# A change to a kernel

A Trainium2 kernel in Tile for eight cores. Each change is traced through the code before it is run; then its result is given, and at the end why.

## The inputs

From the reference program:

~~~python
kernel_name = 'mk_decoder_postln_d1_seqx_r4_e13aba'
~~~

The reference program's inputs, by name, type and shape, before any split over the cores:

~~~text
x: bfloat16 [32, 112, 256]
ctx_1024: bfloat16 [32, 375, 256]
L0_attn_Wq: bfloat16 [256, 256]
L0_attn_bq: bfloat16 [256]
L0_attn_Wk: bfloat16 [256, 256]
L0_attn_bk: bfloat16 [256]
L0_attn_Wv: bfloat16 [256, 256]
L0_attn_bv: bfloat16 [256]
L0_attn_Wo: bfloat16 [256, 256]
L0_attn_bo: bfloat16 [256]
L0_xattn_Wq: bfloat16 [256, 256]
L0_xattn_bq: bfloat16 [256]
L0_xattn_Wk: bfloat16 [256, 256]
L0_xattn_bk: bfloat16 [256]
L0_xattn_Wv: bfloat16 [256, 256]
L0_xattn_bv: bfloat16 [256]
L0_xattn_Wo: bfloat16 [256, 256]
L0_xattn_bo: bfloat16 [256]
L0_ffn_w_gate: bfloat16 [768, 256]
L0_ffn_w_up: bfloat16 [768, 256]
L0_ffn_w_down: bfloat16 [256, 768]
~~~

## The kernel

This version passes the check below. Parts that the changes do not touch are left out, as marked.

~~~python
import numpy as np
import ml_dtypes
from concourse import mybir
import concourse.bass as bass
F32 = mybir.dt.float32
BF = mybir.dt.bfloat16
I16 = mybir.dt.int16
AF = mybir.ActivationFunctionType
OP = mybir.AluOpType
AX = mybir.AxisListType
GROUPS = [list(range(8))]
ALL8 = ("core_a", "core_b", "hbm")
NB, L, S, D, H, DI = 4, 112, 375, 256, 16, 768
ST = 3
SP = S // ST
QMAX = 32767.0
SAFE = 1e20
def input_shard_spec():
    return {
        "x": (ALL8, None, None),
        "ctx_1024": (ALL8, None, None),
        "L0_ffn_w_gate": (ALL8, None),
        "L0_ffn_w_up": (ALL8, None),
        "L0_ffn_w_down": (None, ALL8),
    }
# ... lines 26 to 37 left out
    mask = np.stack([par == 0, par == 1], 1).astype(np.float32)
    ident = np.eye(128, dtype=np.float32)
    ia = np.zeros((128, L), np.float32)
    ia[:L] = np.eye(L)
    ia[L] = 1.0
# ... lines 43 to 45 left out
ZFOLD = ["PDP", "DPD", "PDP", "PDX"]
ORDER = """
# ... lines 48 to 63 left out
x2T3:A
"""
class Plan:
    def __init__(self):
        self.tasks = {}
    def add(self, name, eng, dur, fn, **_):
        assert name not in self.tasks
        self.tasks[name] = (eng if isinstance(eng, str) else next(iter(eng)), fn)
    def emit(self, again=None):
        done = set()
        for word in ORDER.split():
            name, _, e = word.partition(":")
            eng, fn = self.tasks[name]
            done.add(name)
            if again:
                fn = again(name, fn)
                if fn is None:
                    continue
            fn({"A": "ACT", "D": "DVE", "P": "POOL", "": eng}[e])
        assert done == set(self.tasks)
def kernel(tc, ins, outs):
    nc = tc.nc
    out = outs[0]
    g = lambda n: ins[n][tuple(slice(None) for _ in ins[n].shape)]
    c1_np, c2_np = _consts()
    c1_d = nc.inline_tensor(c1_np, name="c1_tab")
    c2_d = nc.inline_tensor(c2_np, name="c2_tab")
    w_loc = nc.dram_tensor("ffn_gu_loc", [128, 384], BF)
    w_all = nc.dram_tensor("ffn_gu_all", [8, 128, 384], BF)
    d_loc = nc.dram_tensor("ffn_d_loc", [96, 256], BF)
    d_all = nc.dram_tensor("ffn_d_all", [8, 96, 256], BF)
    from contextlib import ExitStack
    with ExitStack() as es:
        cp = es.enter_context(tc.tile_pool(name="cp", bufs=1))
        wk = es.enter_context(tc.tile_pool(name="wk", bufs=2))
        sm = es.enter_context(tc.tile_pool(name="sm", bufs=8))
        as_ = ExitStack()
        ap = as_.enter_context(tc.tile_pool(name="ap", bufs=1))
        aw = as_.enter_context(tc.tile_pool(name="aw", bufs=2))
        U32 = mybir.dt.uint32
        junk = ap.tile([128, 512], BF, name="junk")
        nc.vector.memset(junk[:].bitcast(U32), 0)
        wpad = ap.tile([128, 2, 2, H, 32], BF, name="wpad")
        nc.gpsimd.memset(wpad[:].rearrange("p a k h e -> p (a k h) e")[:, :, 16:32].bitcast(U32), 0)
        bqrow = ap.tile([1, H, 32], BF, name="bqrow")
        nc.vector.memset(bqrow[:], 1.0)
        vs = ap.tile([L, NB, H, 17], BF, name="vs")
        nc.gpsimd.memset(vs[:].rearrange("p b h d -> p (b h) d")[:, :, 16:17], 1.0)
        vcd = ap.tile([SP, NB, ST, 8, 3, 16], BF, name="vcd")
        nc.gpsimd.memset(vcd[:].rearrange("p b t a c d -> p (b t a) c d")[:, :, 1].bitcast(U32), 0)
        neghalf = cp.tile([128, 1], F32, name="neghalf")
        nc.gpsimd.memset(neghalf[:], -0.5)
        fw = ap.tile([128, 704], BF, name="fw")
        nc.gpsimd.memset(fw[:].bitcast(U32), 0)
        xs = cp.tile([L + 1, NB, D], BF, name="xs")
        nc.sync.dma_start(out=xs[:L], in_=g("x").rearrange("b p c -> p b c"))
        identb_t = cp.tile([128, 128], BF, name="identb")
        nc.scalar.dma_start(out=identb_t[:], in_=c1_d[:])
        identb = identb_t[:]
        def wload(eng, name):
            t = cp.tile([128, 2, D], BF, name="w_" + name)
            eng.dma_start(out=t[:], in_=g(name).rearrange("(k p) n -> p k n", p=128))
            return t
# ... lines 127 to 129 left out
        c2 = cp.tile([128, 4 * L + L + 2], BF, name="c2")
        nc.sync.dma_start(out=c2[:], in_=c2_d[:])
        kb = c2[:, 0:4 * L].rearrange("p (m j) -> p m j", m=4)
        ia = c2[:, 4 * L:5 * L]
        mask = c2[:, 5 * L:5 * L + 2]
        wv_s = wload(nc.sync, "L0_attn_Wv")
        ctxs = ap.tile([SP, NB, ST, D], BF, name="ctxs")
        def ctx_load(b):
            nc.sync.dma_start(out=ctxs[:, b], in_=g("ctx_1024")[b].rearrange("(p t) c -> p t c", t=ST))
        ctx_load(0)
        wk_c = wload(nc.sync, "L0_xattn_Wk")
        brow = cp.tile([128, 2, D], BF, name="brow")
        nc.gpsimd.dma_start(out=brow[:, 0], in_=g("L0_attn_bv").partition_broadcast(128))
        wv_c = wload(nc.sync, "L0_xattn_Wv")
        wo_s = wload(nc.sync, "L0_attn_Wo")
        bcol16 = cp.tile([128, 2], BF, name="bcol16")
# ... lines 146 to 148 left out
        wq_c = wload(nc.sync, "L0_xattn_Wq")
        ctx_load(1)
        ctx_load(2)
        wo_c = wload(nc.sync, "L0_xattn_Wo")
        ctx_load(3)
        x1 = cp.tile([L + 1, NB, D], BF, name="x1")
# ... lines 155 to 158 left out
        identf_t = cp.tile([128, 128], F32, name="identf")
        nc.gpsimd.tensor_copy(identf_t[:], identb)
        identf = identf_t[:]
        bqp = cp.tile([128, 4], F32, name="bqp")
        bcol = cp.tile([128, 2], F32, name="bcol")
        xT = ap.tile([128, 2, NB * L], BF, name="xT")
        ctxT = ap.tile([128, 2, NB, ST, SP], BF, name="ctxT")
        qT = ap.tile([128, 4, NB * L], BF, name="qT")
        kT = ap.tile([128, 4, NB * L], BF, name="kT")
        kcT = ap.tile([128, 2, NB, ST, SP], BF, name="kcT")
        vc = ap.tile([SP, NB, ST, D], BF, name="vc")
        rzs = ap.tile([L, NB, H], F32, name="rzs")
        zc = ap.tile([SP, NB, ST, 2, 4, 2], F32, name="zc")
        rzc = ap.tile([SP, NB, ST, H], F32, name="rzc")
        guard = cp.tile([128, 8], F32, name="guard")
        nc.gpsimd.memset(guard[:], 0.0)
        ones_g = cp.tile([128, 1], F32, name="ones_g")
        nc.gpsimd.memset(ones_g[:], 1.0)
        gsum = cp.tile([1, 1], F32, name="gsum")
        safe = cp.tile([1, 1], mybir.dt.int32, name="safe")
        x2 = cp.tile([L, NB, D], F32, name="x2")
        x2m = cp.tile([L, NB], F32, name="x2m")
        x2T = cp.tile([128, 2, NB * L], F32, name="x2T")
        wg = cp.tile([128, 4, 8, 96], BF, name="wg")
        wd = cp.tile([128, 6, D], BF, name="wd")
        ps1 = ExitStack()
        pmm = ps1.enter_context(tc.tile_pool(name="pmm", bufs=4, space=bass.MemoryType.PSUM))
        psc = ps1.enter_context(tc.tile_pool(name="psc", bufs=2, space=bass.MemoryType.PSUM))
        def mm_tile(shape, dt=F32):
            return pmm.tile(shape, dt, name="mm", tag="mm")
        def warm(n, src, pool_tile):
            for _ in range(n):
                nc.tensor.matmul(pool_tile[:, :512], src[:, 0:128], src[:, 0:512], start=True, stop=True)
        ones_c = cp.tile([1, 1], BF, name="ones_c")
        nc.vector.memset(ones_c[:], 1.0)
        dummy = cp.tile([1, 1], F32, name="dummy")
        nc.scalar.activation(dummy[:], ones_c[:], AF.Exp)
        PLAN = Plan()
        add = PLAN.add
        P_ = {}
        W_ = {}
        def mm(tok, shape, dt=F32):
            P_[tok] = mm_tile(shape, dt)
            return P_[tok]
        def copy(e, dst, src_):
            if e == "ACT":
                nc.scalar.copy(dst, src_)
            else:
                nc.vector.tensor_copy(dst, src_)
        mmul = nc.tensor.matmul
        def t_warm(e):
            warm(5, junk, mm("warm", [128, 512]))
# ... lines 211 to 213 left out
        def f(e):
            p = mm("bqc", [128, 4])
            for m in range(4):
                mmul(p[:, m:m + 1], bqrow[:, m * 4:(m + 1) * 4].rearrange("p h e -> p (h e)"), ones_c[:], start=True, stop=True)
# ... lines 218 to 220 left out
            def f(e, k=k):
                tp = mm(f"xt{k}", [128, NB * L], BF)
                for b in range(NB):
                    nc.tensor.transpose(tp[:, b * L:(b + 1) * L], xs[:L, b, k * 128:(k + 1) * 128], identb[:L, :L])
# ... lines 225 to 227 left out
            add(f"wpad{i}", "DVE", 202, lambda e, i=i, w=w: nc.vector.tensor_copy(wpad[:, i, :, :, 0:16], w[:].rearrange("p k (h d) -> p k h d", h=H)), at=3700)
        add("bcol", "DVE", 70, lambda e: nc.vector.tensor_copy(bcol[:], bcol16[:]), at=6000)
        for m in range(4):
            for i, nm in enumerate("qk"):
                def f(e, m=m, i=i, nm=nm):
                    p = mm(f"p{nm}{m}", [128, NB, L])
                    for k in range(2):
                        mmul(p[:].rearrange("p b j -> p (b j)"), wpad[:, i, k].rearrange("p h e -> p (h e)")[:, m * 128:(m + 1) * 128], xT[:, k], start=k == 0, stop=k == 1)
                add(f"p{nm}{m}", "PE", 380, f, deps=["xT0", "xT1", f"wpad{i}"], alloc=("mm", f"p{nm}{m}"), at=5150)
            add(f"qT{m}", "ACT", 518, lambda e, m=m: nc.scalar.activation(qT[:, m], P_[f"pq{m}"][:].rearrange("p b j -> p (b j)"), AF.Identity, bias=bqp[:, m:m + 1], scale=1.0), deps=["bqp"], uses=[f"pq{m}"])
            add(f"kT{m}", "DVE", 535, lambda e, m=m: nc.vector.tensor_tensor(kT[:, m].rearrange("p (b j) -> p b j", b=NB), P_[f"pk{m}"][:], kb[:, m].unsqueeze(1).to_broadcast([128, NB, L]), OP.add), uses=[f"pk{m}"])
        def vsl(t, h):
            v = t.rearrange("p a c d -> p a (c d)")
            return v[:, h // 2, 16 * (h % 2):16 * (h % 2) + 32]
        sp16 = lambda a: a.rearrange("p (h d) -> p h d", h=H)
        sp4 = lambda a: a.rearrange("p (a c d) -> p a c d", a=8, c=2)
        def add_ln(pre, py_tok, b, dst, deps_dst):
            def f1(e):
                W_[pre + "st"] = sm.tile([L, 6], F32, name="st")
                nc.vector.bn_stats(W_[pre + "st"][:], P_[py_tok][:])
            def f2(e):
                W_[pre + "ag"] = sm.tile([L, 2], F32, name="ag")
                nc.vector.bn_aggr(W_[pre + "ag"][:], W_[pre + "st"][:])
            def f3(e):
                W_[pre + "ve"] = sm.tile([L, 1], F32, name="ve")
                nc.vector.tensor_scalar(W_[pre + "ve"][:], W_[pre + "ag"][:, 1:2], 1e-5, None, OP.add)
            def f4(e):
                W_[pre + "rs"] = sm.tile([L, 1], F32, name="rs")
                nc.gpsimd.tensor_tensor(W_[pre + "rs"][:], W_[pre + "ve"][:], neghalf[:L], OP.pow)
            def f5(e):
                nc.vector.tensor_scalar(dst, P_[py_tok][:], W_[pre + "ag"][:, 0:1], W_[pre + "rs"][:], OP.subtract, OP.mult)
# ... lines 259 to 263 left out
        e_s, e_c, qc = {}, {}, {}
        last_pool = [None]
        for b in range(NB):
            bs = slice(b * L, (b + 1) * L)
            def f(e, b=b, bs=bs):
                pv = mm(f"pv{b}", [L, D])
                for k in range(2):
                    mmul(pv[:], xT[:, k, bs], wv_s[:, k], start=k == 0, stop=k == 1)
            add(f"pv{b}", "PE", 220, f, deps=["xT0", "xT1"], alloc=("mm", f"pv{b}"), at=6500)
            add(f"vs{b}", "DVE", 335, lambda e, b=b: nc.vector.tensor_tensor(vs[:, b, :, 0:16], sp16(P_[f"pv{b}"][:]), sp16(brow[:L, 0]), OP.add), uses=[f"pv{b}"], at=6500)
            for gp in range(2):
                def f(e, b=b, gp=gp, bs=bs):
                    sp = psc.tile([128, 2, 512], F32, name="sc", tag="sc")
                    P_[f"ss{b}{gp}"] = sp
                    for m in range(4):
                        for gg in range(2):
                            r = 32 * (gp * 2 + gg)
                            mmul(sp[:L, gg, m * L:(m + 1) * L], kT[r:r + 32, m, bs], qT[r:r + 32, m, bs], start=True, stop=True)
                def fe(e, b=b, gp=gp):
                    if b not in e_s:
                        e_s[b] = ap.tile([L, 4, 4, L], BF, name=f"e_s{b}")
                    nc.scalar.activation(e_s[b][:, gp * 2:gp * 2 + 2].rearrange("p g m q -> p g (m q)"), P_[f"ss{b}{gp}"][:L, :, :4 * L], AF.Exp, scale=0.25)
                add(f"ss{b}{gp}", "PE", 240, f, mode="r32", deps=[f"qT{m}" for m in range(4)] + [f"kT{m}" for m in range(4)], alloc=("sc", f"ss{b}{gp}"))
                add(f"se{b}{gp}", "ACT", 798, fe, uses=[f"ss{b}{gp}"])
            def f(e, b=b):
                uz = mm(f"uz{b}", [L, H, 17])
                for h in range(H):
                    mmul(uz[:, h], e_s[b][:, h % 4, h // 4], vs[:, b, h], start=True, stop=True)
            add(f"uz{b}", "PE", 1000, f, deps=[f"se{b}0", f"se{b}1", f"vs{b}"], alloc=("mm", f"uz{b}"))
            add(f"rs{b}", "DVE", 169, lambda e, b=b: nc.vector.reciprocal(rzs[:, b], P_[f"uz{b}"][:, :, 16]), uses=[f"uz{b}"])
            def f(e, b=b):
                W_[f"an{b}"] = aw.tile([L, H, 16], BF, name="an", bufs=4)
                nc.vector.tensor_tensor(W_[f"an{b}"][:], P_[f"uz{b}"][:, :, 0:16], rzs[:, b].unsqueeze(2).to_broadcast([L, H, 16]), OP.mult)
            add(f"an{b}", "DVE", 330, f, deps=[f"rs{b}"], uses=[f"uz{b}"])
            def f(e, b=b):
                t = sm.tile([L, H], F32, name="gt")
                nc.vector.scalar_tensor_tensor(t[:], P_[f"uz{b}"][:, :, 16], 1.0, rzs[:, b], OP.mult, OP.add, accum_out=guard[:L, b:b + 1])
            add(f"gs{b}", "DVE", 90, f, deps=[f"rs{b}"], uses=[f"uz{b}"])
            def f(e, b=b):
                tp = mm(f"at_{b}", [128, 2, L], BF)
                an = W_[f"an{b}"][:].rearrange("p h d -> p (h d)")
                for k in range(2):
                    nc.tensor.transpose(tp[:, k], an[:, k * 128:(k + 1) * 128], identb[:L, :L])
            add(f"at_{b}", "PE", 110, f, deps=[f"an{b}"], alloc=("mm", f"at_{b}"))
            def f(e, b=b):
                W_[f"at{b}"] = aw.tile([128, 2, L], BF, name="at", bufs=4)
                copy(e, W_[f"at{b}"][:], P_[f"at_{b}"][:])
            add(f"at{b}", {"DVE": 181, "ACT": 260}, 0, f, uses=[f"at_{b}"])
            def f(e, b=b):
                py = mm(f"py{b}", [L, D])
                for k in range(2):
                    mmul(py[:], W_[f"at{b}"][:, k], wo_s[:, k], start=k == 0, stop=False)
                mmul(py[:], ia[:L + 1], xs[:, b], start=False, stop=True)
            add(f"py{b}", "PE", 330, f, deps=[f"at{b}"], alloc=("mm", f"py{b}"))
            add_ln(f"s{b}", f"py{b}", b, x1[:L, b], [])
            def f(e, b=b):
                tp = mm(f"x1t{b}", [128, 2, L], BF)
                for k in range(2):
                    nc.tensor.transpose(tp[:, k], x1[:L, b, k * 128:(k + 1) * 128], identb[:L, :L])
            add(f"x1t{b}", "PE", 110, f, deps=[f"s{b}ln"], alloc=("mm", f"x1t{b}"))
            def f(e, b=b):
                W_[f"x1T{b}"] = aw.tile([128, 2, L], BF, name="x1T", bufs=4)
                copy(e, W_[f"x1T{b}"][:], P_[f"x1t{b}"][:])
            add(f"x1T{b}", {"DVE": 181, "ACT": 260}, 0, f, uses=[f"x1t{b}"])
            def f(e, b=b):
                pq = mm(f"pc{b}", [128, 2, L])
                for m in range(2):
                    for k in range(2):
                        mmul(pq[:, m], wq_c[:, k, m * 128:(m + 1) * 128], W_[f"x1T{b}"][:, k], start=k == 0, stop=k == 1)
            add(f"pc{b}", "PE", 200, f, deps=[f"x1T{b}"], alloc=("mm", f"pc{b}"))
            def f(e, b=b):
                q = qc[b] if b in qc else ap.tile([128, 2, 2, L], BF, name=f"qc{b}")
                nc.vector.tensor_tensor(q[:], P_[f"pc{b}"][:].unsqueeze(2).to_broadcast([128, 2, 2, L]), mask.unsqueeze(1).unsqueeze(3).to_broadcast([128, 2, 2, L]), OP.mult)
                qc[b] = q
            add(f"qc{b}", "DVE", 535, f, uses=[f"pc{b}"])
            t0 = [7500, 8500, 10500, 12000][b]
            for k in range(2):
                def f(e, b=b, k=k):
                    tp = mm(f"ct{b}{k}", [128, ST, 128], BF)
                    for t in range(ST):
                        nc.tensor.transpose(tp[:, t, :SP], ctxs[:, b, t, k * 128:(k + 1) * 128], identb[:SP, :SP])
                add(f"ct{b}{k}", "PE", 170, f, alloc=("mm", f"ct{b}{k}"), at=t0, deps=["xt0"])
                add(f"cT{b}{k}", {"DVE": 260, "ACT": 363}, 0, lambda e, b=b, k=k: copy(e, ctxT[:, k, b], P_[f"ct{b}{k}"][:, :, :SP]), uses=[f"ct{b}{k}"])
            for m in range(2):
                def f(e, b=b, m=m):
                    pk = mm(f"ck{b}{m}", [128, ST * SP])
                    for k in range(2):
                        mmul(pk[:], wk_c[:, k, m * 128:(m + 1) * 128], ctxT[:, k, b].rearrange("p t s -> p (t s)"), start=k == 0, stop=k == 1)
                def fk(e, b=b, m=m):
                    dst, src_ = kcT[:, m, b].rearrange("p t s -> p (t s)"), P_[f"ck{b}{m}"][:]
                    if e == "ACT":
                        nc.scalar.activation(dst, src_, AF.Identity, bias=bcol[:, m:m + 1], scale=1.0)
                    else:
                        nc.vector.tensor_scalar(dst, src_, bcol[:, m:m + 1], None, OP.add)
# ... lines 358 to 360 left out
                def f(e, b=b, t=t):
                    pv = mm(f"cv{b}{t}", [SP, D])
                    for k in range(2):
                        mmul(pv[:], ctxT[:, k, b, t], wv_c[:, k], start=k == 0, stop=k == 1)
                add(f"cv{b}{t}", "PE", 220, f, deps=[f"cT{b}0", f"cT{b}1"], alloc=("mm", f"cv{b}{t}"))
                add(f"vc{b}{t}", "DVE", 335, lambda e, b=b, t=t: nc.vector.tensor_tensor(vc[:, b, t], P_[f"cv{b}{t}"][:], brow[:SP, 1], OP.add), uses=[f"cv{b}{t}"])
            for t in range(ST):
                for gp in range(2):
                    def f(e, b=b, t=t, gp=gp):
                        sp = psc.tile([128, 2, 512], F32, name="sc", tag="sc")
                        P_[f"cs{b}{t}{gp}"] = sp
                        for m in range(2):
                            for gg in range(2):
                                r = 32 * (gp * 2 + gg)
                                mmul(sp[:SP, gg, m * 2 * L:(m + 1) * 2 * L], kcT[r:r + 32, m, b, t], qc[b][r:r + 32, m].rearrange("p a l -> p (a l)"), start=True, stop=True)
                    def fe(e, b=b, t=t, gp=gp):
                        if b not in e_c:
                            e_c[b] = ap.tile([SP, ST, 4, 2, 2, L], BF, name=f"e_c{b}")
                        nc.scalar.activation(e_c[b][:, t, gp * 2:gp * 2 + 2].rearrange("p g m a l -> p g (m a l)"), P_[f"cs{b}{t}{gp}"][:SP, :, :4 * L], AF.Exp, scale=0.25)
# ... lines 380 to 384 left out
                def f(e, b=b, t=t):
                    W_[f"zf{b}{t}"] = aw.tile([SP, H, 56], BF, name="zf", bufs=4)
                    ev = e_c[b][:, t].rearrange("p g m a l -> p (g m a) l")
                    (nc.gpsimd if e == "POOL" else nc.vector).tensor_tensor(W_[f"zf{b}{t}"][:], ev[:, :, 0:56], ev[:, :, 56:112], OP.add)
                if hv:
                    add(f"zf{b}{t}", {"POOL": 1829} if zm == "P" else {"DVE": 535}, 0, f, deps=[f"ce{b}{t}0", f"ce{b}{t}1"])
                def f(e, b=b, t=t, nj=nj):
                    pz = mm(f"cz{b}{t}", [128, H, 14])
                    ev = W_[f"zf{b}{t}"][:] if nj == 4 else e_c[b][:, t].rearrange("p g m a l -> p (g m a) l")
                    for c in range(nj):
                        mmul(pz[:], identb[:SP, :], ev[:, :, c * 14:(c + 1) * 14], start=c == 0, stop=c == nj - 1)
                add(f"cz{b}{t}", "PE", 120 * nj, f, deps=[f"zf{b}{t}"] if hv else [f"ce{b}{t}0", f"ce{b}{t}1"], alloc=("mm", f"cz{b}{t}"))
                def f(e, b=b, t=t):
                    nc.vector.tensor_reduce(zc[:, b, t].rearrange("p m g a -> p g m a"), P_[f"cz{b}{t}"][:SP].rearrange("p (g m a) j -> p g m a j", g=4, m=2), AX.X, OP.add)
                add(f"zr{b}{t}", "DVE", 298, f, uses=[f"cz{b}{t}"])
                def f(e, b=b, t=t):
                    nc.vector.reciprocal(rzc[:, b, t], zc[:, b, t].rearrange("p m g a -> p (m g a)"))
                add(f"rz{b}{t}", "DVE", 169, f, deps=[f"zr{b}{t}"])
                def f(e, b=b, t=t):
                    r4 = rzc[:, b, t].rearrange("p (a c) -> p a c", c=2).unsqueeze(3).to_broadcast([SP, 8, 2, 16])
                    ins = (nc.gpsimd if e == "POOL" else nc.vector).tensor_tensor(vcd[:, b, t, :, 0:3:2, :], vc[:, b, t].rearrange("p (a c d) -> p a c d", a=8, c=2), r4, OP.mult)
                    if e == "POOL":
                        last_pool[0] = ins.ins
                add(f"vd{b}{t}", {"POOL": 569, "DVE": 330}, 0, f, deps=[f"rz{b}{t}", f"vc{b}{t}"])
            def f(e, b=b):
                t = sm.tile([SP, ST * H], F32, name="gtc")
                nc.vector.scalar_tensor_tensor(t[:], zc[:, b].rearrange("p t m g a -> p (t m g a)"), 1.0, rzc[:, b].rearrange("p t h -> p (t h)"), OP.mult, OP.add, accum_out=guard[:SP, 4 + b:5 + b])
            add(f"gc{b}", "DVE", 120, f, deps=[f"rz{b}{t}" for t in range(ST)])
            def av(u, m, t, b=b):
                for gg in range(4):
                    for p2 in range(2):
                        mmul(u[32 * gg:32 * gg + 32], vsl(vcd[:, b, t], m * 8 + gg * 2 + p2), e_c[b][:, t, gg, m, p2], start=t == 0 and p2 == 0, stop=t == 2 and p2 == 1, tile_position=(0, 32 * gg))
            if b < NB - 1:
                def f(e, b=b, av=av):
                    u = mm(f"cu{b}", [128, 2, L])
                    for m in range(2):
                        for gg in range(4):
                            for i, (t, p2) in enumerate((t, p2) for t in range(ST) for p2 in range(2)):
                                mmul(u[32 * gg:32 * gg + 32, m], vsl(vcd[:, b, t], m * 8 + gg * 2 + p2), e_c[b][:, t, gg, m, p2], start=i == 0, stop=i == 5, tile_position=(0, 32 * gg))
# ... lines 424 to 429 left out
                        def f(e, b=b, t=t, m=m, av=av):
                            if t == 0:
                                mm(f"cu{b}{m}", [128, L])
                            av(P_[f"cu{b}{m}"], m, t)
# ... lines 434 to 436 left out
            def f(e, b=b):
                W_[f"ca{b}"] = aw.tile([128, 2, L], BF, name="atc", bufs=4)
                if b < NB - 1:
                    copy(e, W_[f"ca{b}"][:], P_[f"cu{b}"][:])
                else:
                    nc.vector.tensor_copy(W_[f"ca{b}"][:, 0], P_[f"cu{b}0"][:])
                    nc.vector.tensor_copy(W_[f"ca{b}"][:, 1], P_[f"cu{b}1"][:])
            add(f"ca{b}", {"DVE": 181, "ACT": 260} if b < NB - 1 else {"DVE": 250}, 0, f, uses=toks, deps=last)
            def f(e, b=b):
                py = mm(f"cy{b}", [L, D])
                for k in range(2):
                    mmul(py[:], W_[f"ca{b}"][:, k], wo_c[:, k], start=k == 0, stop=False)
                mmul(py[:], ia[:L + 1], x1[:, b], start=False, stop=True)
            add(f"cy{b}", "PE", 330, f, deps=[f"ca{b}"], alloc=("mm", f"cy{b}"))
            add_ln(f"c{b}", f"cy{b}", b, x2[:, b], [])
            add(f"xm{b}", "DVE", 331, lambda e, b=b: nc.vector.tensor_reduce(x2m[:, b:b + 1], x2[:, b], AX.X, OP.max, apply_absolute_value=True), deps=[f"c{b}ln"])
            def f(e, b=b):
                tp = mm(f"x2t{b}", [128, 2, L])
                for k in range(2):
                    nc.tensor.transpose(tp[:, k], x2[:, b, k * 128:(k + 1) * 128], identf[:L, :L])
            add(f"x2t{b}", "PE", 400, f, deps=[f"c{b}ln"], alloc=("mm", f"x2t{b}"))
            add(f"x2T{b}", {"ACT": 260, "DVE": 300}, 0, lambda e, b=b, bs=bs: copy(e, x2T[:, :, bs], P_[f"x2t{b}"][:]), uses=[f"x2t{b}"])
        add("gm", "PE", 200, lambda e: mmul(mm("gm", [1, 8])[:], ones_g[:], guard[:], start=True, stop=True), deps=["gs3", "gc3"], alloc=("mm", "gm"))
        def f(e):
            nc.vector.tensor_reduce(gsum[:], P_["gm"][:], AX.X, OP.add)
            nc.vector.tensor_scalar(safe[:], gsum[:], SAFE, None, OP.is_le)
        add("gk", "DVE", 200, f, uses=["gm"])
        fwv = fw[:].rearrange("p (n e) -> p n e", e=32)
        am = ap.tile([128, 22], F32, name="am")
        ws = ap.tile([128, 22], F32, name="ws")
        wi = ap.tile([128, 22], F32, name="wi")
        wqi = ap.tile([128, 22, 32], I16, name="wqi")
        wdq = ap.tile([128, 22, 32], BF, name="wdq")
        gup = ap.tile([128, 2, 2, 96], BF, name="gup")
        dnp = ap.tile([96, 2, 128], BF, name="dnp")
        wdf = wdq[:].rearrange("p n e -> p (n e)")
        add("am", "DVE", 802, lambda e: nc.vector.tensor_reduce(am[:], fwv, AX.X, OP.max, apply_absolute_value=True), at=13000)
        add("ws", "DVE", 80, lambda e: nc.vector.tensor_scalar(ws[:], am[:], 1.0 / 7.0, 1e-12, OP.mult, OP.max), deps=["am"])
        add("wi", "DVE", 206, lambda e: nc.vector.reciprocal(wi[:], ws[:]), deps=["ws"])
        bc3 = lambda a: a.unsqueeze(2).to_broadcast([128, 22, 32])
        add("wqi", "POOL", 1315, lambda e: nc.gpsimd.tensor_tensor(wqi[:], fwv, bc3(wi[:]), OP.mult), deps=["wi"])
        add("wdq", "POOL", 1315, lambda e: nc.gpsimd.tensor_tensor(wdq[:], wqi[:], bc3(ws[:]), OP.mult), deps=["wqi"])
        def f(e):
            tpw = mm("tpw", [128, 2, 2, 96], BF)
            for k in range(2):
                for u in range(2):
                    nc.tensor.transpose(tpw[:, k, u], wdf[0:96, u * 256 + k * 128:u * 256 + (k + 1) * 128], identb[:96, :96])
        add("tpw", "PE", 200, f, deps=["wdq"], alloc=("mm", "tpw"))
        add("gup", {"DVE": 270, "ACT": 380}, 0, lambda e: copy(e, gup[:], P_["tpw"][:]), uses=["tpw"])
        def f(e):
            tpd = mm("tpd", [96, 2, 128], BF)
            for k in range(2):
                nc.tensor.transpose(tpd[:, k], wdf[:, 512 + k * 96:512 + (k + 1) * 96], identb)
        add("tpd", "PE", 120, f, deps=["wdq"], alloc=("mm", "tpd"))
        add("dnp", {"DVE": 200, "ACT": 280}, 0, lambda e: copy(e, dnp[:], P_["tpd"][:]), uses=["tpd"])
        def f(e):
            nc.sync.dma_start(out=w_loc[:], in_=gup[:].rearrange("p k u c -> p (k u c)"))
            nc.sync.dma_start(out=d_loc[:], in_=dnp[:].rearrange("p k c -> p (k c)"))
        add("wst", "SP", 1200, f, deps=["gup", "dnp"])
        def f(e):
            with tc.collective(replica_groups=GROUPS, shared_outs=[w_all[:], d_all[:]], sems=1) as cc:
                (recv,) = cc.sems
                i1 = cc.remote_dma_broadcast_einops(w_all[:].flatten(), w_loc[:].flatten(), remote_sem=recv, repeat="R c -> S (R c)")
                i2 = cc.remote_dma_broadcast_einops(d_all[:].flatten(), d_loc[:].flatten(), remote_sem=recv, repeat="R c -> S (R c)")
                cc.wait_inc(recv, i1 + i2, acquire=[w_all[:], d_all[:]])
        add("wbc", "POOL", 600, f, deps=["wst", "wst_"])
        add("wst_", "DMA", 2500, lambda e: None, deps=["wst"])
        add("wuse", "DMA", 18000, lambda e: None, deps=["wbc"])
        def f(e):
            for k4 in range(4):
                nc.sync.dma_start(out=wg[:, k4], in_=w_all[:, :, k4 * 96:(k4 + 1) * 96].rearrange("r p c -> p r c"))
            nc.sync.dma_start(out=wd[:], in_=d_all[:].rearrange("r i n -> (r i) n").rearrange("(j p) n -> p j n", p=128))
        add("wld", "SP", 3000, f, deps=["wbc"])
        ET = mybir.EngineType
        with tc.manual_schedule(engines={ET.PE, ET.Activation, ET.DVE, ET.Pool}):
            PLAN.emit()
        def less_max(s, P):
            mxs = aw.tile([128, 8], F32, name="mxs")
            nc.vector.tensor_reduce(mxs[:P], s.rearrange("p g (a l) -> p g a l", l=L), AX.X, OP.max)
            d = aw.tile([128, 2, 4, L], F32, name="less")
            nc.vector.tensor_tensor(d[:P], s.rearrange("p g (a l) -> p g a l", l=L), mxs[:P].rearrange("p (g a) -> p g a", g=2).unsqueeze(3).to_broadcast([P, 2, 4, L]), OP.subtract)
            return d
        def again(name, fn):
            def ss(e):
                b, gp = int(name[2]), int(name[3])
                s = psc.tile([128, 2, 512], F32, name="sc", tag="sc")
                for m in range(4):
                    for gg in range(2):
                        r = 32 * (gp * 2 + gg)
                        mmul(s[:L, gg, m * L:(m + 1) * L], qT[r:r + 32, m, b * L:(b + 1) * L], kT[r:r + 32, m, b * L:(b + 1) * L], start=True, stop=True)
                d = less_max(s[:L, :, :4 * L], L)
                ee = aw.tile([L, 2, 4, L], BF, name="ee")
                nc.scalar.activation(ee[:], d[:L], AF.Exp, scale=0.25)
                for gg in range(2):
                    tp = mm("tp", [L, 4, L], BF)
                    for m in range(4):
                        nc.tensor.transpose(tp[:, m], ee[:, gg, m], identb[:L, :L])
                    nc.vector.tensor_copy(e_s[b][:, gp * 2 + gg], tp[:])
            def ce(e):
                b, t, gp = int(name[2]), int(name[3]), int(name[4])
                d = less_max(P_["cs" + name[2:]][:SP, :, :4 * L], SP)
                nc.scalar.activation(e_c[b][:, t, gp * 2:gp * 2 + 2].rearrange("p g m a l -> p g (m a) l"), d[:SP], AF.Exp, scale=0.25)
            if name[:2] in ("ss", "ce"):
                return ss if name[:2] == "ss" else ce
            return fn if name.rstrip("0123456789") in AGAIN or name[0] in "sc" and name[2:] in ("bn", "ag", "ve", "rs", "ln") else None
        AGAIN = "uz rs an at_ at py x1t x1T pc qc cs zf cz zr rz vd cu ca cy xm x2t x2T".split()
        with tc.If(nc.values_load(safe[:], min_val=0, max_val=1) == 0, preferred_fallthrough_block=False):
            PLAN.emit(again)
# ... lines 545 to 547 left out
        fp = es.enter_context(tc.tile_pool(name="fp", bufs=1, reuse_waits="tile"))
        pf = es.enter_context(tc.tile_pool(name="pf", bufs=6, space=bass.MemoryType.PSUM, reuse_waits="tile"))
        pe = es.enter_context(tc.tile_pool(name="pe", bufs=2, space=bass.MemoryType.PSUM, reuse_waits="tile"))
        ones_q = cp.tile([4, 128], F32, name="ones_q")
        nc.gpsimd.memset(ones_q[:], 1.0 / QMAX)
        def gmax(mx, n, name, nwarm=0):
            P = mx.shape[0]
            tp = pe.tile([n, 128], F32, name="ex", tag="ex")
            nc.tensor.transpose(tp[:, :P], mx, identf[:P, :P])
            snd = cp.tile([n, 1], F32, name="snd_" + name)
            nc.vector.tensor_reduce(snd[:], tp[:, :P], AX.X, OP.max)
            rcv = cp.tile([n, 8], F32, name="rcv_" + name)
            with tc.collective(replica_groups=GROUPS, shared_outs=[rcv[:]], sems=1) as cc:
                (rs_,) = cc.sems
                inc = cc.remote_dma_broadcast_einops(rcv[:], snd[:], remote_sem=rs_, repeat="R p f -> S p (R f)")
                cc.wait_inc(rs_, inc, acquire=[rcv[:]])
            if nwarm:
                warm(nwarm, wd[:].rearrange("p j c -> p (j c)"), pf.tile([128, 512], F32, name="pt", tag="pt"))
            m = cp.tile([128, n], F32, name="m_" + name)
            bc = pe.tile([128, n, 8], F32, name="ex3", tag="ex")
            if n == 1:
                rhs = rcv[:]
            else:
                dg = cp.tile([n, n, 8], F32, name="dg_" + name)
                nc.vector.tensor_tensor(dg[:], rcv[:].unsqueeze(1).to_broadcast([n, n, 8]), identf[:n, :n].unsqueeze(2).to_broadcast([n, n, 8]), OP.mult)
                rhs = dg[:].rearrange("p a r -> p (a r)")
            nc.tensor.matmul(bc[:].rearrange("p a r -> p (a r)"), ones_q[:n], rhs, start=True, stop=True)
            nc.vector.tensor_reduce(m[:], bc[:], AX.X, OP.max)
            return m
        with tc.manual_schedule(engines={ET.PE, ET.Activation, ET.DVE, ET.Pool}):
            N = NB * L
            V = nc.vector
            flat = lambda t: t.rearrange("p a b -> p (a b)")
            small = lambda name: fp.tile([128, 1], F32, name=name)
            mx1 = sm.tile([L, 1], F32, name="mx1")
            V.tensor_reduce(mx1[:], x2m[:], AX.X, OP.max)
            sgd = fp.tile([1, 1], F32, name="sgd")
            nc.scalar.activation(sgd[:], mx1[0:1], AF.Sigmoid)
            wsrc = flat(wd[:])
            mq1 = gmax(mx1[:], 1, "x", 6)
            s1 = small("s1")
            V.tensor_scalar(s1[:], mq1[:], 1e-12, None, OP.max)
            i1_ = small("i1")
            V.reciprocal(i1_[:], s1[:])
            warm(4, wsrc, pf.tile([128, 512], F32, name="pt", tag="pt"))
            xqi = fp.tile([128, 2, N], I16, name="xqi")
            xqb = fp.tile([128, 2, N], BF, name="xqb")
            for k in range(2):
                if k == 0:
                    V.tensor_scalar(xqi[:, k], x2T[:, k], i1_[:], None, OP.mult)
                else:
                    nc.scalar.activation(xqi[:, k], x2T[:, k], AF.Copy, scale=i1_[:])
                V.tensor_scalar(xqb[:, k], xqi[:, k], s1[:], None, OP.mult)
            x2h = fp.tile([L, NB, D], BF, name="x2h")
            nc.gpsimd.tensor_copy(x2h[:], x2[:])
            x2l = fp.tile([L, NB, D], BF, name="x2l")
            nc.gpsimd.tensor_tensor(x2l[:], x2[:], x2h[:], OP.subtract)
            gu = [fp.tile([128, 6, N], BF, name="gate_b"), fp.tile([128, 6, N], BF, name="up_b")]
            sg0 = fp.tile([128, 6, N], BF, name="sg0")
            aa = [fp.tile([128, 2, 2, N], BF, name=f"aa{c}") for c in range(3)]
            ab = [fp.tile([128, 2, 2, N], BF, name=f"ab{c}") for c in range(3)]
            ta = [fp.tile([128, 2, N], BF, name=f"ta{c}") for c in range(3)]
            tb = [fp.tile([128, 2, N], BF, name=f"tb{c}") for c in range(3)]
            m4 = fp.tile([128, 4], F32, name="m4")
            fa = [fp.tile([128, 2, N >> max(0, i - 1)], BF, name=f"fa{i}") for i in range(4)]
            fb = [fp.tile([128, 2, N >> max(0, i - 1)], BF, name=f"fb{i}") for i in range(4)]
            mul = lambda eng, o_, x_, y_: eng.tensor_tensor(flat(o_), flat(x_), flat(y_), OP.mult)
            def tmax(o_, x_, y_):
                V.tensor_tensor(o_, x_, y_, OP.max)
            def absv(c, u):
                V.tensor_scalar(flat(aa[c][:, u]).bitcast(I16), flat(gu[u][:, 2 * c:2 * c + 2]).bitcast(I16), 0x7FFF, None, OP.bitwise_and)
            for c in range(3):
                pts = {}
                for u in (1, 0):
                    for j in (2 * c, 2 * c + 1):
                        pts[u, j] = pf.tile([128, N], F32, name="pt", tag="pt")
# ... lines 624 to 654 left out
            s2 = fp.tile([128, 2], F32, name="s2")
            V.tensor_scalar(s2[:], mq[:, 0:2], 1e-12, None, OP.max)
            i2_ = fp.tile([128, 2], F32, name="i2")
            V.reciprocal(i2_[:], s2[:])
            s3, s4, f3, f4, t3, t4 = (small(n) for n in ("s3", "s4", "f3", "f4", "t3", "t4"))
            def scales():
                V.scalar_tensor_tensor(s3[:], mq[:, 0:1], 2.5e-5, mq[:, 2:3], OP.mult, OP.add)
                V.scalar_tensor_tensor(t4[:], mq[:, 0:1], 0.8, s3[:], OP.mult, OP.add)
                V.tensor_scalar(s3[:], s3[:], 1e-12, None, OP.max)
                V.scalar_tensor_tensor(t4[:], t4[:], mq[:, 1:2], mq[:, 3:4], OP.mult, OP.add)
                V.reciprocal(f3[:], s3[:])
                V.tensor_scalar(s4[:], t4[:], 1e-12, None, OP.max)
                V.scalar_tensor_tensor(f3[:], s2[:, 0:1], 1.0 / 65536.0, f3[:], OP.mult, OP.mult)
                V.reciprocal(f4[:], s4[:])
                V.scalar_tensor_tensor(f4[:], s3[:], s2[:, 1:2], f4[:], OP.mult, OP.mult)
            gi = fp.tile([128, 6, N], I16, name="gi")
            ui = fp.tile([128, 6, N], I16, name="ui")
            sg = fp.tile([128, 6, N], BF, name="sg")
            si = fp.tile([128, 6, N], mybir.dt.uint16, name="si")
            g2 = fp.tile([128, 6, N], BF, name="g2")
            g3 = fp.tile([128, 6, N], I16, name="g3")
            o = fp.tile([128, 6, N], BF, name="o")
            oi = fp.tile([128, 6, N], I16, name="oi")
            ob = fp.tile([128, 6, N], BF, name="ob")
            wds = fp.tile([128, 6, D], BF, name="wds")
            py = [pf.tile([L, D], F32, name="py", tag="pt") for b in range(NB)]
# ... lines 681 to 696 left out
            def sig_int(c):
                V.tensor_scalar(fl(si, c), fl(sg, c), 65536.0, 65535.0, OP.mult, OP.min)
            def silu(eng, c):
                eng.tensor_tensor(fl(g2, c), fl(si, c), fl(gi, c), OP.mult)
            def times_up(c):
                V.tensor_tensor(fl(o, c), fl(g3, c), fl(ui, c), OP.mult)
# ... lines 703 to 720 left out
            warm(11, g2[:, 0:2].rearrange("p a b -> p (a b)"), pf.tile([128, 512], F32, name="pt", tag="pt"))
# ... lines 722 to 725 left out
            yb = fp.tile([L, NB, D], BF, name="yb")
            st = fp.tile([L, NB, 6], F32, name="st3")
            ag = fp.tile([L, NB, 2], F32, name="ag3")
            ve = fp.tile([L, NB], F32, name="ve3")
            rs = fp.tile([L, NB], F32, name="rs3")
            nm = fp.tile([L, NB], F32, name="nm3")
# ... lines 732 to 746 left out
        ya = fp.tile([L, 8, NB * D], BF, name="ya")
# ... lines 748 to 756 left out
~~~

## The check

Each version is built for the chip and then run in the instruction-level simulator with its race detector on. The run must end, and the outputs must be finite and agree with the reference within bounds. A version can fail by a data race, a semaphore race, a deadlock, NaN or inf, wrong values, a read of memory that it has not written, or a refusal by the build. The simulator fills memory that was never written with NaN and refuses most reads of bytes that still belong to an earlier tile. Tile gives a tile its slot at its first write; tiles of one tag take their slots in the order in which the code first writes them, while other ready work may be reordered; a deadlock over slots is found when the kernel is built. The race detector takes semaphore waits and drains, with what follows from them, as order. Queue order serves between TensorE's matmuls and transposes, except in the row-tile case below; on another engine it does not order a compute instruction's write after an earlier compute instruction's read, whatever the distance. It also counts as data races, when nothing orders them, two engines on one PSUM bank and 32-partition quadrant, reads included; two matmuls from different row tiles of one tiling mode into one bank and quadrant; and two Pool instructions in which different Q7 cores both read or both write the same 16 partitions, the cores being counted from each operand's start partition. A wait on an engine's compute instruction covers its earlier compute instructions. Most reads of SBUF or PSUM bytes last written under another tensor's name are refused, padding included.

## Change 1, to the kernel above

~~~diff
--- before.py
+++ after.py
@@ -61,7 +61,7 @@
 vd21:D zf30 cu1 ce321 zf31 cs320 c0ln ca1:A cz31 ce320 zr22 xm0 cy1 rz22 cz30 zr31 vd22:P gc2 c1bn cz32 zr30 c1ag
 rz31 rz30 vd31:D x2t0 vd30:P zr32 cu2 x2T0:A c1ve rz32 c1rs vd32:D gc3 cu300 cu301 cu310 ca2:A cu311 c1ln cu312
 cu302 cy2 ca3 x2t1 xm1 c2bn cy3 gm x2T1:A c2ag c3bn c2ve c3ag c2rs c3ve gk c3rs c2ln c3ln x2t2 xm2 x2t3 x2T2:A xm3
-x2T3:A
+x2T3:A mx mt sn
 """
 class Plan:
     def __init__(self):
@@ -69,17 +69,13 @@
     def add(self, name, eng, dur, fn, **_):
         assert name not in self.tasks
         self.tasks[name] = (eng if isinstance(eng, str) else next(iter(eng)), fn)
-    def emit(self, again=None):
+    def emit(self):
         done = set()
         for word in ORDER.split():
             name, _, e = word.partition(":")
             eng, fn = self.tasks[name]
+            fn({"A": "ACT", "D": "DVE", "P": "POOL", "": eng}[e])
             done.add(name)
-            if again:
-                fn = again(name, fn)
-                if fn is None:
-                    continue
-            fn({"A": "ACT", "D": "DVE", "P": "POOL", "": eng}[e])
         assert done == set(self.tasks)
 def kernel(tc, ins, outs):
     nc = tc.nc
@@ -178,6 +174,8 @@
         safe = cp.tile([1, 1], mybir.dt.int32, name="safe")
         x2 = cp.tile([L, NB, D], F32, name="x2")
         x2m = cp.tile([L, NB], F32, name="x2m")
+        mx1 = cp.tile([L, 1], F32, name="mx1")
+        snd1 = cp.tile([1, 1], F32, name="snd1")
         x2T = cp.tile([128, 2, NB * L], F32, name="x2T")
         wg = cp.tile([128, 4, 8, 96], BF, name="wg")
         wd = cp.tile([128, 6, D], BF, name="wd")
@@ -332,7 +330,7 @@
                         mmul(pq[:, m], wq_c[:, k, m * 128:(m + 1) * 128], W_[f"x1T{b}"][:, k], start=k == 0, stop=k == 1)
             add(f"pc{b}", "PE", 200, f, deps=[f"x1T{b}"], alloc=("mm", f"pc{b}"))
             def f(e, b=b):
-                q = qc[b] if b in qc else ap.tile([128, 2, 2, L], BF, name=f"qc{b}")
+                q = ap.tile([128, 2, 2, L], BF, name=f"qc{b}")
                 nc.vector.tensor_tensor(q[:], P_[f"pc{b}"][:].unsqueeze(2).to_broadcast([128, 2, 2, L]), mask.unsqueeze(1).unsqueeze(3).to_broadcast([128, 2, 2, L]), OP.mult)
                 qc[b] = q
             add(f"qc{b}", "DVE", 535, f, uses=[f"pc{b}"])
@@ -461,6 +459,9 @@
             nc.vector.tensor_reduce(gsum[:], P_["gm"][:], AX.X, OP.add)
             nc.vector.tensor_scalar(safe[:], gsum[:], SAFE, None, OP.is_le)
         add("gk", "DVE", 200, f, uses=["gm"])
+        add("mx", "DVE", 80, lambda e: nc.vector.tensor_reduce(mx1[:], x2m[:], AX.X, OP.max), deps=[f"xm{b}" for b in range(NB)])
+        add("mt", "PE", 190, lambda e: nc.tensor.transpose(mm("mt", [1, 128])[:, :L], mx1[:], identf[:L, :L]), deps=["mx"], alloc=("mm", "mt"))
+        add("sn", "DVE", 180, lambda e: nc.vector.tensor_reduce(snd1[:], P_["mt"][:, :L], AX.X, OP.max), uses=["mt"])
         fwv = fw[:].rearrange("p (n e) -> p n e", e=32)
         am = ap.tile([128, 22], F32, name="am")
         ws = ap.tile([128, 22], F32, name="ws")
@@ -510,38 +511,110 @@
         ET = mybir.EngineType
         with tc.manual_schedule(engines={ET.PE, ET.Activation, ET.DVE, ET.Pool}):
             PLAN.emit()
-        def less_max(s, P):
-            mxs = aw.tile([128, 8], F32, name="mxs")
-            nc.vector.tensor_reduce(mxs[:P], s.rearrange("p g (a l) -> p g a l", l=L), AX.X, OP.max)
-            d = aw.tile([128, 2, 4, L], F32, name="less")
-            nc.vector.tensor_tensor(d[:P], s.rearrange("p g (a l) -> p g a l", l=L), mxs[:P].rearrange("p (g a) -> p g a", g=2).unsqueeze(3).to_broadcast([P, 2, 4, L]), OP.subtract)
-            return d
-        def again(name, fn):
-            def ss(e):
-                b, gp = int(name[2]), int(name[3])
+        def shifted_exp(s, P, dst):
+            s = s.rearrange("p g (a l) -> p g a l", l=L)
+            mxs = aw.tile([128, 2, 4], F32, name="mxs", bufs=1)
+            nc.vector.tensor_reduce(mxs[:P], s, AX.X, OP.max)
+            d = aw.tile([128, 2, 4, L], F32, name="less", bufs=1)
+            nc.vector.tensor_tensor(d[:P], s, mxs[:P].unsqueeze(3).to_broadcast([P, 2, 4, L]), OP.subtract)
+            nc.scalar.activation(dst, d[:P], AF.Exp, scale=0.25)
+        def transposed(src_, dt):
+            tp = mm_tile([128, 2, L], dt)
+            for k in range(2):
+                nc.tensor.transpose(tp[:, k], src_[:, k * 128:(k + 1) * 128], (identb if dt == BF else identf)[:L, :L])
+            return tp
+        def slow_ln(py, dst):
+            st = sm.tile([L, 6], F32, name="st")
+            nc.vector.bn_stats(st[:], py[:])
+            ag = sm.tile([L, 2], F32, name="ag")
+            nc.vector.bn_aggr(ag[:], st[:])
+            nc.vector.tensor_scalar(ag[:, 1:2], ag[:, 1:2], 1e-5, None, OP.add)
+            rs = sm.tile([L, 1], F32, name="rs")
+            nc.gpsimd.tensor_tensor(rs[:], ag[:, 1:2], neghalf[:L], OP.pow)
+            nc.vector.tensor_scalar(dst, py[:], ag[:, 0:1], rs[:], OP.subtract, OP.mult)
+        def project(lhs, w, res):
+            py = mm_tile([L, D])
+            for k in range(2):
+                mmul(py[:], lhs[:, k], w[:, k], start=k == 0, stop=False)
+            mmul(py[:], ia[:L + 1], res, start=False, stop=True)
+            return py
+        def slow(b):
+            one = lambda a: a.rearrange("p o c -> p (o c)")
+            bl = bass.ds(b * L, L)
+            et = aw.tile([L, 2, 4, L], BF, name="et", bufs=1)
+            qk = aw.tile([128, 2, 4, L], BF, name="qk", bufs=1)
+            nc.vector.tensor_copy(qk[:, 0], qT[:, :, bl])
+            nc.vector.tensor_copy(qk[:, 1], kT[:, :, bl])
+            ek = aw.tile([L, 4, 4, L], BF, name="ek", bufs=1)
+            for gp in range(2):
                 s = psc.tile([128, 2, 512], F32, name="sc", tag="sc")
                 for m in range(4):
                     for gg in range(2):
                         r = 32 * (gp * 2 + gg)
-                        mmul(s[:L, gg, m * L:(m + 1) * L], qT[r:r + 32, m, b * L:(b + 1) * L], kT[r:r + 32, m, b * L:(b + 1) * L], start=True, stop=True)
-                d = less_max(s[:L, :, :4 * L], L)
-                ee = aw.tile([L, 2, 4, L], BF, name="ee")
-                nc.scalar.activation(ee[:], d[:L], AF.Exp, scale=0.25)
+                        mmul(s[:L, gg, m * L:(m + 1) * L], qk[r:r + 32, 0, m], qk[r:r + 32, 1, m], start=True, stop=True)
+                shifted_exp(s[:L, :, :4 * L], L, et[:])
                 for gg in range(2):
-                    tp = mm("tp", [L, 4, L], BF)
+                    tp = mm_tile([L, 4, L], BF)
                     for m in range(4):
-                        nc.tensor.transpose(tp[:, m], ee[:, gg, m], identb[:L, :L])
-                    nc.vector.tensor_copy(e_s[b][:, gp * 2 + gg], tp[:])
-            def ce(e):
-                b, t, gp = int(name[2]), int(name[3]), int(name[4])
-                d = less_max(P_["cs" + name[2:]][:SP, :, :4 * L], SP)
-                nc.scalar.activation(e_c[b][:, t, gp * 2:gp * 2 + 2].rearrange("p g m a l -> p g (m a) l"), d[:SP], AF.Exp, scale=0.25)
-            if name[:2] in ("ss", "ce"):
-                return ss if name[:2] == "ss" else ce
-            return fn if name.rstrip("0123456789") in AGAIN or name[0] in "sc" and name[2:] in ("bn", "ag", "ve", "rs", "ln") else None
-        AGAIN = "uz rs an at_ at py x1t x1T pc qc cs zf cz zr rz vd cu ca cy xm x2t x2T".split()
-        with tc.If(nc.values_load(safe[:], min_val=0, max_val=1) == 0, preferred_fallthrough_block=False):
-            PLAN.emit(again)
+                        nc.tensor.transpose(tp[:, m], et[:, gg, m], identb[:L, :L])
+                    nc.vector.tensor_copy(ek[:, gp * 2 + gg], tp[:])
+            uz = mm_tile([L, H, 17])
+            for h in range(H):
+                mmul(uz[:, h], ek[:, h % 4, h // 4], vs[:, bass.ds(b, 1), h].rearrange("p o d -> p (o d)"), start=True, stop=True)
+            rz = aw.tile([L, H], F32, name="rz", bufs=1)
+            nc.vector.reciprocal(rz[:], uz[:, :, 16])
+            an = aw.tile([L, H, 16], BF, name="an", bufs=4)
+            nc.vector.tensor_tensor(an[:], uz[:, :, 0:16], rz[:].unsqueeze(2).to_broadcast([L, H, 16]), OP.mult)
+            at = aw.tile([128, 2, L], BF, name="at", bufs=4)
+            nc.vector.tensor_copy(at[:], transposed(an[:].rearrange("p h d -> p (h d)"), BF)[:])
+            x1b = one(x1[:, bass.ds(b, 1)])
+            slow_ln(project(at, wo_s, one(xs[:, bass.ds(b, 1)])), x1b[:L])
+            x1T = aw.tile([128, 2, L], BF, name="x1T", bufs=4)
+            nc.vector.tensor_copy(x1T[:], transposed(x1b[:L], BF)[:])
+            pq = mm_tile([128, 2, L])
+            for m in range(2):
+                for k in range(2):
+                    mmul(pq[:, m], wq_c[:, k, m * 128:(m + 1) * 128], x1T[:, k], start=k == 0, stop=k == 1)
+            q = aw.tile([128, 2, 2, L], BF, name="qs", bufs=1)
+            nc.vector.tensor_tensor(q[:], pq[:].unsqueeze(2).to_broadcast([128, 2, 2, L]), mask.unsqueeze(1).unsqueeze(3).to_broadcast([128, 2, 2, L]), OP.mult)
+            ec = aw.tile([SP, 4, 2, 2, L], BF, name="ec", bufs=1)
+            zs = aw.tile([SP, 4, 2, 2], F32, name="zs", bufs=1)
+            vd = aw.tile([SP, 8, 3, 16], BF, name="vd", bufs=1)
+            acc = aw.tile([128, 2, L], F32, name="acc", bufs=1)
+            nc.vector.memset(vd[:, :, 1], 0.0)
+            nc.vector.memset(acc[:], 0.0)
+            with tc.For_i(0, ST) as t:
+                kt = aw.tile([128, 2, SP], BF, name="kt", bufs=1)
+                nc.vector.tensor_copy(kt[:], kcT[:, :, bass.ds(b, 1), bass.ds(t, 1)].rearrange("p m o u s -> p m (o u s)"))
+                for gp in range(2):
+                    s = psc.tile([128, 2, 512], F32, name="sc", tag="sc")
+                    for m in range(2):
+                        for gg in range(2):
+                            r = 32 * (gp * 2 + gg)
+                            mmul(s[:SP, gg, m * 2 * L:(m + 1) * 2 * L], kt[r:r + 32, m], q[r:r + 32, m].rearrange("p a l -> p (a l)"), start=True, stop=True)
+                    shifted_exp(s[:SP, :, :4 * L], SP, ec[:, gp * 2:gp * 2 + 2].rearrange("p g m a l -> p g (m a) l"))
+                nc.vector.tensor_reduce(zs[:].rearrange("p g m a -> p (g m a)"), ec[:].rearrange("p g m a l -> p (g m a) l"), AX.X, OP.add)
+                nc.vector.reciprocal(zs[:], zs[:])
+                vt = vc[:, bass.ds(b, 1), bass.ds(t, 1)].rearrange("p o u c -> p (o u c)").rearrange("p (m g a d) -> p m g a d", m=2, g=4, a=2)
+                for m in range(2):
+                    nc.vector.tensor_tensor(vd[:, m * 4:m * 4 + 4, 0:3:2, :], vt[:, m], zs[:, :, m].unsqueeze(3).to_broadcast([SP, 4, 2, 16]), OP.mult)
+                u = mm_tile([128, 2, L])
+                for m in range(2):
+                    for gg in range(4):
+                        for p2 in range(2):
+                            mmul(u[32 * gg:32 * gg + 32, m], vsl(vd[:], m * 8 + gg * 2 + p2), ec[:, gg, m, p2], start=p2 == 0, stop=p2 == 1, tile_position=(0, 32 * gg))
+                nc.vector.tensor_tensor(acc[:], acc[:], u[:], OP.add)
+            ca = aw.tile([128, 2, L], BF, name="atc", bufs=4)
+            nc.vector.tensor_copy(ca[:], acc[:])
+            x2b = one(x2[:, bass.ds(b, 1)])
+            slow_ln(project(ca, wo_c, x1b), x2b)
+            nc.vector.tensor_reduce(x2m[:, bass.ds(b, 1)], x2b, AX.X, OP.max, apply_absolute_value=True)
+            nc.vector.tensor_copy(x2T[:, :, bl], transposed(x2b, F32)[:])
+        with tc.If(nc.values_load(safe[:], min_val=0, max_val=1) == 0, preferred_fallthrough_block=True):
+            with tc.For_i(0, NB) as b:
+                slow(b)
+            for name in ("mx", "mt", "sn"):
+                PLAN.tasks[name][1](None)
         tc.hold_ready_signals(GROUPS, last_pool[0])
         ps1.close()
         as_.close()
@@ -551,11 +624,14 @@
         ones_q = cp.tile([4, 128], F32, name="ones_q")
         nc.gpsimd.memset(ones_q[:], 1.0 / QMAX)
         def gmax(mx, n, name, nwarm=0):
-            P = mx.shape[0]
-            tp = pe.tile([n, 128], F32, name="ex", tag="ex")
-            nc.tensor.transpose(tp[:, :P], mx, identf[:P, :P])
-            snd = cp.tile([n, 1], F32, name="snd_" + name)
-            nc.vector.tensor_reduce(snd[:], tp[:, :P], AX.X, OP.max)
+            if mx is None:
+                snd = snd1
+            else:
+                P = mx.shape[0]
+                tp = pe.tile([n, 128], F32, name="ex", tag="ex")
+                nc.tensor.transpose(tp[:, :P], mx, identf[:P, :P])
+                snd = cp.tile([n, 1], F32, name="snd_" + name)
+                nc.vector.tensor_reduce(snd[:], tp[:, :P], AX.X, OP.max)
             rcv = cp.tile([n, 8], F32, name="rcv_" + name)
             with tc.collective(replica_groups=GROUPS, shared_outs=[rcv[:]], sems=1) as cc:
                 (rs_,) = cc.sems
@@ -579,12 +655,10 @@
             V = nc.vector
             flat = lambda t: t.rearrange("p a b -> p (a b)")
             small = lambda name: fp.tile([128, 1], F32, name=name)
-            mx1 = sm.tile([L, 1], F32, name="mx1")
-            V.tensor_reduce(mx1[:], x2m[:], AX.X, OP.max)
             sgd = fp.tile([1, 1], F32, name="sgd")
-            nc.scalar.activation(sgd[:], mx1[0:1], AF.Sigmoid)
+            nc.scalar.activation(sgd[:], snd1[:], AF.Sigmoid)
             wsrc = flat(wd[:])
-            mq1 = gmax(mx1[:], 1, "x", 6)
+            mq1 = gmax(None, 1, "x", 6)
             s1 = small("s1")
             V.tensor_scalar(s1[:], mq1[:], 1e-12, None, OP.max)
             i1_ = small("i1")
~~~

### Trace

1. The diff, in order.
   - ORDER gains `mx mt sn`.
   - `emit` loses `again`.
   - `cp` gains `mx1` [112,1] and `snd1` [1,1], both F32.
   - `qc` always allocates its tile.
   - Three tasks: `mx` (DVE, x2m to mx1), `mt` (PE, an `mm` slot), `sn` (DVE, to snd1).
   - The fallback in the `If` becomes `slow(b)` in `For_i(0, NB)` with an inner `For_i(0, ST)`, new `aw` tags and `mm`/`sc` PSUM tiles.
   - `preferred_fallthrough_block` becomes True, and `last_pool[0]` is no longer rewritten inside the If.
   - `gmax(None, …)` sends `snd1`. The sigmoid preload reads `snd1`.

2. `emit`. Each word is looked up, called and added to `done`; the assert compares with all tasks. Three names are added to both ORDER and `tasks`, so the sets still agree. The three lambdas ignore `e`, so `PLAN.tasks[name][1](None)` is a legal call.

3. New tasks in the fast path. `mx` reads `x2m[:]`, four columns. Columns 0 to 3 come from `xm0`…`xm3`, all earlier in ORDER (`xm3` stands just before `x2T3:A`). The Trainium skill, on VectorE, warns that the pipeline drain does not protect a same-engine read after write; these are Tile accesses, so Tile emits the wait. `mt` transposes mx1 [112,1] with `identf[:L, :L]` into [1,112] F32 of a one-bank tile: fp32 in and out. `sn` reads only `[:, :L]`, the 112 columns written, so columns 112 to 127 are not read. Closed.

4. Does `mt` lack an `mm` slot? There are four. The earlier tiles `x2t2`, `gm`, `x2t3` and `cy3` have their readers (`x2T2`, `gk`, `x2T3`, `c3ln`) before it in ORDER. Their releases do not depend on `mt`, so no cycle forms.

5. `snd1` afterwards. The first write is `sn`; the If may write it again. `activation(sgd, snd1[:])` is [1,1] to [1,1]. In gmax with n = 1, `rcv_x` is [1,8], `snd1` [1,1], the same shape as the former `snd_x`. Does the broadcast start before `sn`? The source is tracked as a tile of that name, and a DVE write precedes it in trace order. `P` and `tp` are used only inside the else branch, and `bc` takes an `ex` slot as before. `mx1` is not read after the If. The value is the same maximum over x2m.

6. `hold_ready_signals(GROUPS, last_pool[0])`. `last_pool` is set in the main pass by POOL `vd` tasks: the visible end of ORDER has `vd30:P` and then `vd32:D`, so the last Pool one is `vd30`, not None. It lies before the If. The slow body has Pool instructions (`pow`) after it, but those write `rs` tiles and not a remote destination; `rcv` is a `cp` tile of its own. No hazard appears.

7. Slow path, scores. With b = 0, gp = 0, the pairs r = 0 and 32 go to `gg` = 0 and 1, each bank being 512 fp32. So one row tile writes one bank; with gp = 1, r = 64 and 96 go to the other `sc` slot. On reuse, the slot waits for DVE's readers. Each bank's write has 4 × 112 = 448 columns. qk is a static copy of `qT[:, :, bl]`, [128,4,112] into `qk[:, 0]`. Scores are [query,key]; the four transposes per gg give [key,query] into `ek[:, gp*2+gg]`. `ek[:, h % 4, h // 4]` matches the old `e_s` order.

8. Slow path, first attention output. `uz` is [112,16,17], 1088 bytes, one bank. `vs[:, bass.ds(b, 1), h]` flattens to [112,17], a moving operand. `xs[:, bass.ds(b,1)]` gives [113,256] against `ia[:113]`. Row 112 of xs and x1 is needed; its loading is in omitted lines, and the removed path used the same rows through `py` and `cy`. `x1b[:L]` is written by slow_ln, leaving row 112.

9. Slow path, inner loop, t = 0, 1, 2. `kt` is [128,2,125] from kcT. Score width is 2 × 224 = 448. `shifted_exp` views it as [125,2,4,112]; the destination `ec[:, gp*2:gp*2+2]` has (m a) = 4, agreeing. After gp = 1 all of ec is written before the sum. zs is [g,m,a]; `zs[:, :, m]` is [125,4,2], and `vt[:, m]` is [125,4,2,16], so head m*8+g*2+a is right. `vd[:, m*4:m*4+4, 0:3:2, :]` is [125,4,2,16]; plane 1 is memset once. `u` groups over p2 only, with sums across t in fp32 `acc`, memset first. Does m = 1's `start` lose m = 0? It clears bits over the bank and quadrant, not data, and m = 0's group is already closed. That rests on the Trainium skill's PSUM page. Closed.

10. Could `ec` and `zs`, created before the inner loop and first written in it, upset slots? All accesses are in the loop, every trip rewrites them before reading, and each has its own tag with bufs=1. `acc` and `vd` are written before the loop and live across it, with nothing else on their tags. No cycle of slots is shown.

11. PSUM pressure in slow: uz, transposes, projections and `u` each die at a DVE copy before many more come; at most about two live of four `mm` slots. Banks: 4 + 2 × 2 = 8, as before.

12. Operand legality. DVE operations with PSUM have one PSUM input. `pow` on Pool uses SBUF `ag` and `neghalf`. bf16 transposes go into bf16 PSUM tiles, fp32 into fp32 with `identf`. The acc add has SBUF and PSUM. `x2T[:, :, bl]` receives [128,2,112]. Matmul operands with a register offset lie in the free dimension only; whether the builder accepts each is not shown to be otherwise.

13. Space. New `aw`: et 1792, qk 1792, ek 3584, rz 64, qs 896, ec 3584, zs 64, vd 768, acc 896, kt about 512, less 3584, mxs 32: about 17.6 KB. Removed: less 7168, ee 3584, mxs 64: about 10.8 KB. Growth is near 6.8 KB. ap is about 119 KB, other aw about 14.6 KB, cp some 32 KB and sm 3 KB: about 187 KB in total against about 208 KiB. It fits with margin. `fp` comes after as_ closes, and cp barely changes.

14. Weighing. The fast path only moves a reduction earlier, with every byte written before its read. The riskiest new access is the remote send reading `snd1`, closed by the `sn` task's tracked write before it. The remaining risk is the build of nested dynamic loops in the If with register offsets. Forecast: it passes.

Verdict before the run: it passes the check (chance of passing: 75 in 100).

### Result

The version was refused by the build.

~~~text
AssertionError: a register-held lhsT / LDWEIGHTS address is not supported with float32 operands
~~~

## Why change 1 failed

Another version passed the same check. Against the failing version:

~~~diff
--- before.py
+++ after.py
@@ -606,10 +606,11 @@
                 nc.vector.tensor_tensor(acc[:], acc[:], u[:], OP.add)
             ca = aw.tile([128, 2, L], BF, name="atc", bufs=4)
             nc.vector.tensor_copy(ca[:], acc[:])
-            x2b = one(x2[:, bass.ds(b, 1)])
-            slow_ln(project(ca, wo_c, x1b), x2b)
-            nc.vector.tensor_reduce(x2m[:, bass.ds(b, 1)], x2b, AX.X, OP.max, apply_absolute_value=True)
-            nc.vector.tensor_copy(x2T[:, :, bl], transposed(x2b, F32)[:])
+            x2b = aw.tile([L, D], F32, name="x2b", bufs=1)
+            slow_ln(project(ca, wo_c, x1b), x2b[:])
+            nc.vector.tensor_copy(one(x2[:, bass.ds(b, 1)]), x2b[:])
+            nc.vector.tensor_reduce(x2m[:, bass.ds(b, 1)], x2b[:], AX.X, OP.max, apply_absolute_value=True)
+            nc.vector.tensor_copy(x2T[:, :, bl], transposed(x2b[:], F32)[:])
         with tc.If(nc.values_load(safe[:], min_val=0, max_val=1) == 0, preferred_fallthrough_block=True):
             with tc.For_i(0, NB) as b:
                 slow(b)
~~~

The rule comes from the message: the build takes no register-held address for the stationary operand (lhsT) of a matmul with float32 operands.

In `slow(b)`, `b` is the register of `tc.For_i(0, NB)`. `x2` is F32, so `x2b = one(x2[:, bass.ds(b, 1)])` is an F32 view whose start address is held in a register. The line `transposed(x2b, F32)` passes it on as `src_[:, k * 128:(k + 1) * 128]`. In a PE transpose, `out = in.T @ identity`, so that data is the lhsT.

The message names no line, but this is the only such operand. The `x1b[:L]` transposes are BF, `vs`, `xs` and `x1b` with `bass.ds` are otherwise bf16 moving operands, and `mt` and `identf` have fixed addresses. The bf16 transpose of `x1b` also stays in the version that passed.

The repair makes `x2b` a fixed `aw` tile, writes the layer norm there, and transposes that. For `x2` the register offset remains only on a DVE output, `one(x2[:, bass.ds(b, 1)])`. This cures the fault, because the offending operand is gone. The replaced fallback did the same fp32 transpose from `x2[:, b, …]`, but there `b` was a Python integer and the address a constant.

On a chip. The build refuses this version, so no program exists and nothing reaches a chip.

The trace in hindsight. Step 12 went wrong. It noted "fp32 into fp32 with `identf`" and, apart from that, "Matmul operands with a register offset lie in the free dimension only; whether the builder accepts each is not shown to be otherwise". That closed the question on the absence of a rule, and never put the two facts together on one operand.

The printed code supports the pairing: `x2 = cp.tile([L, NB, D], F32, name="x2")`, `bass.ds(b, 1)` with a loop register, and `transposed(x2b, F32)`, where the data is the stationary side. Listing each TensorE operand in `slow` by dtype, side and address kind leaves a single fp32, stationary, register-held one. The exact refusal still needed knowledge of the builder.

Step 14 named the dynamic build as the remaining risk, but in general terms, and ranked the `snd1` send above it. The byte counts of step 13 and the slot argument of step 4 hold on recount.

To carry over. When a Python-unrolled body becomes a `For_i` body, list every TensorE operand with its side, dtype and address kind. A float32 stationary operand, the input of a PE transpose included, must not have a register-held address.
